# A change to a kernel

A Trainium2 kernel in Tile for eight cores. Each change is traced through the code before it is run; then its result is given, and at the end why.

## The inputs

From the reference program:

~~~python
kernel_name = 'mk_adj_resnorm_d2_adj_r2_33b544'
_drawn_inputs = setup_float32
def setup_float32(seed: int=0):
    np.random.seed(seed)
    _w = jnp.asarray
    def _rec_inputs():
        import jax
        import jax.numpy as jnp
        _gk = jax.random.key(0)
        x = -0.000929 + 1 * jax.random.normal(jax.random.fold_in(_gk, 1), (8192, 128), jnp.float32)
        _a = jax.random.bernoulli(jax.random.fold_in(_gk, 2), 0.000244141, (8192, 8192))
        _a = jnp.logical_or(_a, jnp.swapaxes(_a, -1, -2))
        _a = jnp.logical_or(_a, jnp.eye(8192, dtype=bool))
        _af = _a.astype(jnp.float32)
        _af = _af * jax.random.uniform(jax.random.fold_in(_gk, 3), (8192, 8192), jnp.float32, 0.05, 1)
        adj = _af
        return (x, adj)
    x, adj = _rec_inputs()
    def _L0_gnn_setup():
        import jax, jax.numpy as jnp
        import numpy as np
        N = 4096
        IN_DIM = 128
        OUT_DIM = 128
        key = jax.random.key(0)
        k1, k2, k3, k4 = jax.random.split(key, 4)
        X = jax.random.normal(k1, (N, IN_DIM), dtype=jnp.float32)
        A = jax.random.uniform(k2, (N, N), dtype=jnp.float32)
        limit = float(np.sqrt(6.0 / (IN_DIM + OUT_DIM)))
        W = jax.random.uniform(k3, (OUT_DIM, IN_DIM), dtype=jnp.float32, minval=-limit, maxval=limit)
        b = jnp.zeros((OUT_DIM,), dtype=jnp.float32)
        return {'X': X, 'A': A, 'W': W, 'b': b}
    _L0_gnn_all = _L0_gnn_setup()
    _L0_gnn_in = {k: v for k, v in _L0_gnn_all.items() if k in ('W', 'b')}
    del _L0_gnn_all
    def _L1_gnn_setup():
        import jax, jax.numpy as jnp
        import numpy as np
        N = 8192
        F_IN = 128
        F_OUT = 128
        K = 3
        key = jax.random.key(0)
        k1, k2, k3 = jax.random.split(key, 3)
        x = jax.random.normal(k1, (N, F_IN), dtype=jnp.float32)
        L_tilde = jax.random.normal(k2, (N, N), dtype=jnp.float32) / jnp.sqrt(jnp.float32(N))
        weight = jax.random.normal(k3, (K, F_IN, F_OUT), dtype=jnp.float32) * (1.0 / np.sqrt(F_IN))
        bias = jnp.zeros((F_OUT,), dtype=jnp.float32)
        return {'x': x, 'L_tilde': L_tilde, 'weight': weight, 'bias': bias}
    _L1_gnn_all = _L1_gnn_setup()
    _L1_gnn_in = {k: v for k, v in _L1_gnn_all.items() if k in ('weight', 'bias')}
    del _L1_gnn_all
    return {'x': x, 'adj': adj, 'L0_gnn_W': _L0_gnn_in['W'], 'L0_gnn_b': _L0_gnn_in['b'], 'L1_gnn_weight': _L1_gnn_in['weight'], 'L1_gnn_bias': _L1_gnn_in['bias']}
def setup_float32(seed=0):
    import zlib
    import numpy as np
    out = dict(_drawn_inputs(seed))
    spreads = {'L0_gnn_b': (0.0, 0.1), 'L1_gnn_bias': (0.0, 0.335)}
    factors = {}
    for name, (base, spread) in spreads.items():
        noise = np.random.default_rng([zlib.crc32(name.encode()), seed]).standard_normal(out[name].shape)
        drawn = base * np.exp(spread * noise) if base else spread * noise
        out[name] = jnp.asarray(drawn.astype(out[name].dtype))
    for name, factor in factors.items():
        out[name] = (out[name] * factor).astype(out[name].dtype)
    return out
def setup_inputs():
    return {k: jnp.asarray(v).astype(jnp.bfloat16) for k, v in setup_float32(0).items()}
~~~

## The kernel

This version passes the check below.

~~~python
import numpy as np
import concourse.bass as bass
import concourse.tile as tile
from concourse import mybir
BF = mybir.dt.bfloat16
F32 = mybir.dt.float32
AL = mybir.AluOpType
ACTF = mybir.ActivationFunctionType
ENG = mybir.EngineType
ALLC = [list(range(8))]
C8 = ("core_a", "core_b", "hbm")
def input_shard_spec():
    return {"x": (C8, None), "adj": (C8, None)}
def _consts():
    p = np.arange(128)
    sel = (p[:, None] % 32 == np.arange(32)[None, :]).astype(np.float32)
    idn = np.eye(128, dtype=np.float32)
    return np.concatenate([sel, idn], axis=1)
def kernel(tc, ins, outs):
    nc = tc.nc
    x, adj = ins["x"], ins["adj"]
    out = outs[0]
    PSUM = bass.MemoryType.PSUM
    adjv = adj[:, :].rearrange("(t g i e) (q k) -> t e g q i k", t=4, g=4, i=32, e=2, q=4, k=2048)
    xv = x[:, :].rearrange("(t p e) f -> p t (e f)", t=4, p=128, e=2)
    outv = out[:, :].rearrange("(c t p e) f -> t p c (e f)", c=8, t=4, p=128, e=2)
    ctab = nc.inline_tensor(_consts(), name="ctab")
    with (
        tc.sbuf_pool(name="keep", bufs=1) as keep,
        tc.sbuf_pool(name="sm", bufs=4) as sm,
        tc.sbuf_pool(name="big", bufs=2) as big,
        tc.tile_pool(name="acc", bufs=5, space=PSUM) as accp,
        tc.tile_pool(name="aux", bufs=3, space=PSUM) as auxp,
        tc.manual_schedule(engines={ENG.PE}),
    ):
        AT = [keep.tile([128, 32, 128], F32, name=f"at{m}") for m in range(8)]
        ATb = [a[:].bitcast(BF).rearrange("p b (i e) -> p b i e", e=2) for a in AT]
        base = keep.tile([128, 8, 128], F32, name="base")
        P1 = keep.tile([128, 8, 128], F32, name="P1")
        xo = keep.tile([128, 8, 128], BF, name="xo")
        cst = keep.tile([128, 160], F32, name="cst")
        idb = keep.tile([128, 128], BF, name="idb")
        wl0 = keep.tile([128, 128], BF, name="wl0")
        wT0 = keep.tile([128, 128], BF, name="wT0")
        wk = keep.tile([128, 3, 128], BF, name="wk")
        wcat = keep.tile([128, 4, 128], BF, name="wcat")
        b0 = keep.tile([128, 128], BF, name="b0")
        b1 = keep.tile([128, 128], BF, name="b1")
        dinv = keep.tile([128, 8], F32, name="dinv")
        one = keep.tile([128, 1], F32, name="one")
        mhalf = keep.tile([128, 1], F32, name="mhalf")
        eps = keep.tile([128, 1], F32, name="eps")
        sel, idf = cst[:, 0:32], cst[:, 32:160]
        def mms(acc, row, ks, src, first, last):
            t, e = row // 2, row % 2
            n = len(ks)
            for i, (a, m) in enumerate(ks):
                nc.tensor.matmul(
                    acc[t][:, e, :],
                    lhsT=ATb[row][:, 8 * (m // 2) + a, :, m % 2],
                    rhs=src(a, m),
                    start=(first and i == 0 and e == 0),
                    stop=(last and i == n - 1),
                    skip_group_check=True,
                )
        def stats(pre):
            st = sm.tile([128, 6], F32, name="st")
            mv = sm.tile([128, 2], F32, name="mv")
            rs = sm.tile([128, 2], F32, name="rs")
            nc.vector.bn_stats(out=st[:], in_=pre)
            nc.vector.bn_aggr(out=mv[:], in_=st[:])
            nc.scalar.activation(rs[:, 0:1], mv[:, 1:2], ACTF.Sqrt, bias=eps[:])
            nc.vector.reciprocal(out=rs[:, 1:2], in_=rs[:, 0:1])
            return mv, rs
        acc = [accp.tile([128, 2, 128], F32, tag="acc", name="acc") for t in range(4)]
        x1Ts = {}
        def boundary_a(m):
            x1b = big.tile([128, 128], BF, tag="x1b", name="x1b")
            pre = big.tile([128, 128], F32, tag="wpre", name="pre")
            nc.vector.scalar_tensor_tensor(
                out=pre[:], in0=acc[m // 2][:, m % 2, :], scalar=dinv[:, m : m + 1], in1=base[:, m, :],
                op0=AL.mult, op1=AL.add,
            )
            mv, rs = stats(pre[:])
            nc.vector.tensor_scalar(
                out=x1b[:], in0=pre[:], scalar1=mv[:, 0:1], scalar2=rs[:, 1:2], op0=AL.subtract, op1=AL.mult
            )
            px = auxp.tile([128, 128], BF, tag="aux", name="px1")
            nc.tensor.transpose(px[:], x1b[:], idb[:])
            x1Ts[m] = big.tile([128, 128], BF, tag="x1T", name="x1T")
            nc.vector.tensor_copy(out=x1Ts[m][:], in_=px[:])
        def boundary_b(m):
            pp = auxp.tile([128, 3, 128], F32, tag="aux", name="pp")
            nc.tensor.matmul(pp[:], lhsT=x1Ts[m][:], rhs=wcat[:, 0:3, :], start=True, stop=False, skip_group_check=True)
            nc.tensor.matmul(pp[:, 2, :], lhsT=x1Ts[m][:], rhs=wcat[:, 3, :], start=False, stop=True, skip_group_check=True)
            nc.scalar.copy(xo[:, m, :], pp[:, 0, :])
            nc.scalar.copy(P1[:, m, :], pp[:, 1, :])
            nc.vector.tensor_tensor(out=base[:, m, :], in0=pp[:, 2, :], in1=b1[:], op=AL.add)
        with tc.sbuf_pool(name="ph1", bufs=1) as ph1:
            nat = [ph1.tile([128, 2048], BF, name=f"nat{i}") for i in range(8)]
            Y = [ph1.tile([128, 8, 128], BF, name=f"Y{m}") for m in range(8)]
            junk = P1[:].rearrange("p a f -> p (a f)").bitcast(BF)
            ym = [ph1.tile([128, 128], BF, name=f"ym{m}") for m in range(8)]
            z = ph1.tile([128, 8, 128], F32, name="z")
            nc.scalar.dma_start(out=cst[:], in_=ctab[:, :])
            nc.scalar.dma_start(out=xo[:].rearrange("p (t e) f -> p t (e f)", e=2), in_=xv)
            nc.gpsimd.dma_start(out=wl0[:], in_=ins["L0_gnn_W"][:, :])
            nc.gpsimd.dma_start(out=wk[:], in_=ins["L1_gnn_weight"][:, :, :].rearrange("k f o -> f k o"))
            nc.gpsimd.dma_start(out=b0[:], in_=ins["L0_gnn_b"][:].rearrange("(o f) -> o f", o=1).to_broadcast([128, 128]))
            nc.gpsimd.dma_start(out=b1[:], in_=ins["L1_gnn_bias"][:].rearrange("(o f) -> o f", o=1).to_broadcast([128, 128]))
            nc.vector.memset(one[:], 1.0)
            nc.vector.memset(mhalf[:], -0.5)
            nc.vector.memset(eps[:], 1e-5)
            warm = sm.tile([128, 1], F32, name="warm")
            nc.scalar.activation(warm[:], one[:], ACTF.Sqrt)
            nc.vector.tensor_copy(out=idb[:], in_=idf)
            pw = auxp.tile([128, 128], BF, tag="aux", name="pw")
            nc.tensor.transpose(pw[:], wl0[:], idb[:])
            nc.vector.tensor_copy(out=wT0[:], in_=pw[:])
            for h in range(2):
                px = auxp.tile([128, 4, 128], BF, tag="aux", name="px")
                for j in range(4):
                    nc.tensor.transpose(px[:, j, :], xo[:, 4 * h + j, :], idb[:])
                xT = big.tile([128, 4, 128], BF, tag="w1k", name="xT")
                nc.vector.tensor_copy(out=xT[:], in_=px[:])
                pz = auxp.tile([128, 4, 128], F32, tag="aux", name="pz")
                for j in range(4):
                    nc.tensor.matmul(pz[:, j, :], lhsT=xT[:, j, :], rhs=wT0[:], start=True, stop=True)
                nc.vector.tensor_copy(out=z[:, 4 * h : 4 * h + 4, :], in_=pz[:])
            wd = big.tile([128, 128], F32, tag="wpre", name="wd")
            for d, s in ((0, 2), (1, 1)):
                nc.gpsimd.tensor_copy(out=wcat[:, d, :], in_=wk[:, s, :])
            nc.gpsimd.tensor_tensor(out=wd[:], in0=wk[:, 0, :], in1=wk[:, 2, :], op=AL.subtract)
            nc.gpsimd.tensor_tensor(out=wd[:], in0=wd[:], in1=idf, op=AL.add)
            nc.gpsimd.tensor_copy(out=wcat[:, 2, :], in_=wd[:])
            nc.gpsimd.tensor_tensor(out=wcat[:, 3, :], in0=wd[:], in1=wcat[:, 2, :], op=AL.subtract)
            for m in range(8):
                nc.gpsimd.tensor_tensor(out=base[:, m, :], in0=xo[:, m, :], in1=b0[:], op=AL.add)
            ysrc = lambda a, m: Y[m][:, a, :]
            started = set()
            def blk(r, k):
                mms(acc, r, [(a, k) for a in range(8)], ysrc, first=(r // 2 not in started), last=(k == 7))
                started.add(r // 2)
            def own(m):
                nc.tensor.matmul(
                    acc[m // 2][:, m % 2, :], lhsT=idb[:], rhs=ym[m][:], start=(m // 2 not in started), stop=False,
                    skip_group_check=True,
                )
                started.add(m // 2)
            def load_and_degree(m):
                t, e = m // 2, m % 2
                D = sm.tile([128, 4], F32, name="D")
                for g in range(4):
                    nt = nat[(4 * m + g) % 8]
                    ld = nc.sync.dma_start(out=nt[:], in_=adjv[t, e, g])
                    loads.append(ld.ins)
                    if len(loads) > AHEAD:
                        tc.add_manual_dep(
                            ld.ins, loads[-1 - AHEAD].name,
                            mybir.DependencyInfo(mybir.DependencyClass.Sync, mybir.DependencyReason.DATA),
                            reason="few loads in flight, so that a broadcast does not queue behind many",
                        )
                    def turn():
                        nc.vector.transpose(
                            out=AT[m][:, :, 32 * g : 32 * g + 32].rearrange("p b (h i) -> p b h i", h=2),
                            in_=nt[:].bitcast(F32).rearrange("p (h b i) -> p b h i", h=2, i=16),
                        )
                    if g == 3:
                        nc.vector.tensor_scalar(
                            out=nt[:], in0=nt[:], scalar1=1.0, scalar2=0.0,
                            op0=AL.mult, op1=AL.add, accum_out=D[:, g : g + 1],
                        )
                    else:
                        nc.scalar.activation(junk, nt[:], ACTF.Copy, accum_out=D[:, g : g + 1])
                    turn()
                pd = auxp.tile([128, 1], F32, tag="aux", name="pd")
                for g in range(4):
                    nc.tensor.matmul(
                        pd[32 * g : 32 * g + 32, :], lhsT=sel, rhs=D[:, g : g + 1], start=True, stop=True,
                        skip_group_check=True,
                    )
                return pd
            def make_y(m, pd):
                dg = sm.tile([128, 4], F32, name="dg")
                di = dinv[:, m : m + 1]
                if m < 7:
                    nc.vector.tensor_scalar(out=dg[:, 0:1], in0=pd[:], scalar1=1.0, scalar2=None, op0=AL.add)
                    nc.gpsimd.tensor_scalar(
                        out=dg[:, 1:2], in0=dg[:, 0:1], scalar1=0.0, scalar2=None, op0=AL.is_equal
                    )
                    nc.gpsimd.tensor_tensor(out=dg[:, 2:3], in0=dg[:, 0:1], in1=dg[:, 1:2], op=AL.add)
                    nc.gpsimd.tensor_tensor(out=dg[:, 3:4], in0=dg[:, 2:3], in1=mhalf[:], op=AL.pow)
                    nc.gpsimd.tensor_tensor(out=di, in0=dg[:, 3:4], in1=dg[:, 1:2], op=AL.subtract)
                    eng = nc.gpsimd
                else:
                    nc.vector.tensor_scalar(
                        out=dg[:, 0:1], in0=pd[:], scalar1=1.0, scalar2=0.0, op0=AL.add, op1=AL.is_equal
                    )
                    nc.vector.scalar_tensor_tensor(
                        out=dg[:, 1:2], in0=pd[:], scalar=1.0, in1=dg[:, 0:1], op0=AL.add, op1=AL.add
                    )
                    nc.vector.reciprocal(out=dg[:, 2:3], in_=dg[:, 1:2])
                    nc.scalar.activation(dg[:, 3:4], dg[:, 2:3], ACTF.Sqrt)
                    nc.vector.tensor_tensor(out=di, in0=dg[:, 3:4], in1=dg[:, 0:1], op=AL.subtract)
                    eng = nc.vector
                eng.tensor_scalar(
                    out=ym[m][:], in0=z[:, m, :], scalar1=di, scalar2=0.0, op0=AL.mult, op1=AL.add
                )
            AHEAD = 3
            loads = []
            hold = {5: 1, 6: 2}
            todo = []
            with tc.collective(replica_groups=ALLC, shared_outs=[y[:] for y in Y], sems=8) as cc:
                for m in range(8):
                    pd = load_and_degree(m)
                    with tc.high_priority():
                        make_y(m, pd)
                        cc.remote_dma_broadcast_einops(
                            Y[m][:], ym[m][:], remote_sem=cc.sems[m], repeat="R (a p) f -> S (R p) a f", sizes={"p": 16}
                        )
                    cc.wait_inc(cc.sems[m], 16, acquire=[Y[m][:]])
                    if m < 7:
                        todo += [(m, k) for k in range(m - 1)]
                        if m:
                            todo += [(r, m - 1) for r in range(m + 1)]
                        todo.append((m, None))
                        n = len(todo) - hold.get(m, 0)
                        for r, k in todo[:n]:
                            own(r) if k is None else blk(r, k)
                        todo = todo[n:]
                for r, k in todo + [(r, 6) for r in range(7)] + [(7, k) for k in range(2)]:
                    own(r) if k is None else blk(r, k)
                own(7)
                for r in range(4):
                    blk(r, 7)
                boundary_a(0)
                blk(4, 7)
                boundary_a(1)
                boundary_b(0)
                blk(5, 7)
                boundary_a(2)
                boundary_b(1)
                blk(6, 7)
                boundary_a(3)
                boundary_b(2)
                for k in range(2, 8):
                    blk(7, k)
                    if k % 2:
                        boundary_b(2 + k // 2)
                        boundary_a(3 + k // 2)
        with tc.sbuf_pool(name="ph2", bufs=1, reuse_waits="tile") as ph2:
            G = [ph2.tile([128, 8, 128], BF, name=f"G{t}") for t in range(8)]
            Q = [ph2.tile([128, 8, 256], BF, name=f"Q{t}") for t in range(4)]
            O = [ph2.tile([128, 8, 256], BF, name=f"O{t}") for t in range(4)]
            gsrc = lambda a, m: G[m][:, a, :]
            qsrc = lambda a, m: Q[m // 2][:, a, (m % 2) * 128 : (m % 2) * 128 + 128]
            acc2 = [accp.tile([128, 2, 128], F32, tag="acc", name="acc") for t in range(4)]
            al8 = lambda k: [(a, k) for a in range(8)]
            with tc.collective(replica_groups=ALLC, shared_outs=[g[:] for g in G], sems=8) as cc:
                def send(m):
                    cc.remote_dma_broadcast_einops(
                        G[m][:], xo[:, m, :], remote_sem=cc.sems[m], repeat="R (a p) f -> S (R p) a f", sizes={"p": 16}
                    )
                    cc.wait_inc(cc.sems[m], 16, acquire=[G[m][:]])
                for m in range(6):
                    send(m)
                for r in range(8):
                    mms(acc2, r, al8(0), gsrc, first=True, last=False)
                    if r == 0:
                        boundary_b(6)
                        send(6)
                    if r == 1:
                        boundary_a(7)
                    if r == 2:
                        boundary_b(7)
                        send(7)
                for k in range(1, 4):
                    for r in range(8):
                        mms(acc2, r, al8(k), gsrc, first=False, last=False)
            with tc.collective(replica_groups=ALLC, shared_outs=[g[:] for g in Q + O], sems=9) as cc:
                for t in range(4):
                    for r in (2 * t, 2 * t + 1):
                        for k in range(4, 8):
                            mms(acc2, r, al8(k), gsrc, first=False, last=(k == 7))
                    qm = big.tile([128, 2, 128], BF, tag="snd", name="qm")
                    nc.vector.scalar_tensor_tensor(
                        out=qm[:], in0=acc2[t][:], scalar=2.0, in1=P1[:, 2 * t : 2 * t + 2, :],
                        op0=AL.mult, op1=AL.add,
                    )
                    cc.remote_dma_broadcast_einops(
                        Q[t][:], qm[:].rearrange("p e f -> p (e f)"), remote_sem=cc.sems[t],
                        repeat="R (a p) f -> S (R p) a f", sizes={"p": 16},
                    )
                    cc.wait_inc(cc.sems[t], 16, acquire=[Q[t][:]])
                acc3 = [accp.tile([128, 2, 128], F32, tag="acc", name="acc") for t in range(4)]
                for k in range(4):
                    for r in range(8):
                        mms(acc3, r, al8(k), qsrc, first=(k == 0), last=False)
                def finish(rows, sem):
                    t = rows[0] // 2
                    om = big.tile([128, 2, 128], BF, tag="snd", name="om")
                    e0, e1 = rows[0] % 2, rows[-1] % 2 + 1
                    for r in rows:
                        pre = big.tile([128, 128], F32, tag="wpre", name="pre")
                        nc.vector.tensor_tensor(out=pre[:], in0=acc3[t][:, r % 2, :], in1=base[:, r, :], op=AL.add)
                        mv, rs = stats(pre[:])
                        nc.vector.tensor_scalar(
                            out=om[:, r % 2, :], in0=pre[:], scalar1=mv[:, 0:1], scalar2=rs[:, 1:2],
                            op0=AL.subtract, op1=AL.mult,
                        )
                    cc.remote_dma_broadcast_einops(
                        O[t][:, :, 128 * e0 : 128 * e1], om[:, e0:e1, :].rearrange("p e f -> p (e f)"),
                        remote_sem=sem, repeat="R p f -> S p R f",
                    )
                    cc.wait_inc(sem, 16, acquire=[O[t][:, :, 128 * e0 : 128 * e1]])
                for t in range(4):
                    for r in (2 * t, 2 * t + 1):
                        for k in range(4, 8):
                            mms(acc3, r, al8(k), qsrc, first=False, last=(k == 7))
                        if t == 3:
                            finish([r], cc.sems[4 + r - 3 if r == 7 else 7])
                    if t < 3:
                        finish([2 * t, 2 * t + 1], cc.sems[4 + t])
                    nc.sync.dma_start(out=outv[t], in_=O[t][:])
~~~

## The check

Each version is built for the chip and then run in the instruction-level simulator with its race detector on. The run must end, and the outputs must be finite and agree with the reference within bounds. A version can fail by a data race, a semaphore race, a deadlock, NaN or inf, wrong values, a read of memory that it has not written, or a refusal by the build. The simulator fills memory that was never written with NaN and refuses most reads of bytes that still belong to an earlier tile. Tile gives a tile its slot at its first write; tiles of one tag take their slots in the order in which the code first writes them, while other ready work may be reordered; a deadlock over slots is found when the kernel is built. The race detector takes semaphore waits and drains, with what follows from them, as order. Queue order serves between TensorE's matmuls and transposes, except in the row-tile case below; on another engine it does not order a compute instruction's write after an earlier compute instruction's read, whatever the distance. It also counts as data races, when nothing orders them, two engines on one PSUM bank and 32-partition quadrant, reads included; two matmuls from different row tiles of one tiling mode into one bank and quadrant; and two Pool instructions in which different Q7 cores both read or both write the same 16 partitions, the cores being counted from each operand's start partition. A wait on an engine's compute instruction covers its earlier compute instructions. Most reads of SBUF or PSUM bytes last written under another tensor's name are refused, padding included.

## Change 1, to the kernel above

~~~diff
--- before.py
+++ after.py
@@ -31,7 +31,7 @@
         tc.sbuf_pool(name="big", bufs=2) as big,
         tc.tile_pool(name="acc", bufs=5, space=PSUM) as accp,
         tc.tile_pool(name="aux", bufs=3, space=PSUM) as auxp,
-        tc.manual_schedule(engines={ENG.PE}),
+        tc.manual_schedule(engines={ENG.PE, ENG.DVE, ENG.Activation}),
     ):
         AT = [keep.tile([128, 32, 128], F32, name=f"at{m}") for m in range(8)]
         ATb = [a[:].bitcast(BF).rearrange("p b (i e) -> p b i e", e=2) for a in AT]
@@ -74,22 +74,31 @@
             return mv, rs
         acc = [accp.tile([128, 2, 128], F32, tag="acc", name="acc") for t in range(4)]
         x1Ts = {}
-        def boundary_a(m):
-            x1b = big.tile([128, 128], BF, tag="x1b", name="x1b")
+        def b_norm(m):
             pre = big.tile([128, 128], F32, tag="wpre", name="pre")
             nc.vector.scalar_tensor_tensor(
                 out=pre[:], in0=acc[m // 2][:, m % 2, :], scalar=dinv[:, m : m + 1], in1=base[:, m, :],
                 op0=AL.mult, op1=AL.add,
             )
-            mv, rs = stats(pre[:])
+            st = sm.tile([128, 6], F32, name="st")
+            mv = sm.tile([128, 2], F32, name="mv")
+            rs = sm.tile([128, 2], F32, name="rs")
+            nc.vector.bn_stats(out=st[:], in_=pre[:])
+            nc.vector.bn_aggr(out=mv[:], in_=st[:])
+            nc.scalar.activation(rs[:, 0:1], mv[:, 1:2], ACTF.Sqrt, bias=eps[:])
+            x1Ts[m] = (pre, mv, rs)
+        def b_turn(m):
+            pre, mv, rs = x1Ts[m]
+            nc.vector.reciprocal(out=rs[:, 1:2], in_=rs[:, 0:1])
+            x1b = big.tile([128, 128], BF, tag="x1b", name="x1b")
             nc.vector.tensor_scalar(
                 out=x1b[:], in0=pre[:], scalar1=mv[:, 0:1], scalar2=rs[:, 1:2], op0=AL.subtract, op1=AL.mult
             )
             px = auxp.tile([128, 128], BF, tag="aux", name="px1")
             nc.tensor.transpose(px[:], x1b[:], idb[:])
             x1Ts[m] = big.tile([128, 128], BF, tag="x1T", name="x1T")
-            nc.vector.tensor_copy(out=x1Ts[m][:], in_=px[:])
-        def boundary_b(m):
+            nc.scalar.copy(x1Ts[m][:], px[:])
+        def b_mix(m):
             pp = auxp.tile([128, 3, 128], F32, tag="aux", name="pp")
             nc.tensor.matmul(pp[:], lhsT=x1Ts[m][:], rhs=wcat[:, 0:3, :], start=True, stop=False, skip_group_check=True)
             nc.tensor.matmul(pp[:, 2, :], lhsT=x1Ts[m][:], rhs=wcat[:, 3, :], start=False, stop=True, skip_group_check=True)
@@ -172,19 +181,20 @@
                         )
                     else:
                         nc.scalar.activation(junk, nt[:], ACTF.Copy, accum_out=D[:, g : g + 1])
-                    turn()
+                    if 4 * m + g < 31:
+                        turn()
                 pd = auxp.tile([128, 1], F32, tag="aux", name="pd")
                 for g in range(4):
                     nc.tensor.matmul(
                         pd[32 * g : 32 * g + 32, :], lhsT=sel, rhs=D[:, g : g + 1], start=True, stop=True,
                         skip_group_check=True,
                     )
-                return pd
+                return pd, turn
             def make_y(m, pd):
                 dg = sm.tile([128, 4], F32, name="dg")
                 di = dinv[:, m : m + 1]
                 if m < 7:
-                    nc.vector.tensor_scalar(out=dg[:, 0:1], in0=pd[:], scalar1=1.0, scalar2=None, op0=AL.add)
+                    nc.scalar.activation(dg[:, 0:1], pd[:], ACTF.Identity, bias=one[:])
                     nc.gpsimd.tensor_scalar(
                         out=dg[:, 1:2], in0=dg[:, 0:1], scalar1=0.0, scalar2=None, op0=AL.is_equal
                     )
@@ -212,13 +222,15 @@
             todo = []
             with tc.collective(replica_groups=ALLC, shared_outs=[y[:] for y in Y], sems=8) as cc:
                 for m in range(8):
-                    pd = load_and_degree(m)
+                    pd, turn = load_and_degree(m)
                     with tc.high_priority():
                         make_y(m, pd)
                         cc.remote_dma_broadcast_einops(
                             Y[m][:], ym[m][:], remote_sem=cc.sems[m], repeat="R (a p) f -> S (R p) a f", sizes={"p": 16}
                         )
                     cc.wait_inc(cc.sems[m], 16, acquire=[Y[m][:]])
+                    if m == 7:
+                        turn()
                     if m < 7:
                         todo += [(m, k) for k in range(m - 1)]
                         if m:
@@ -228,26 +240,23 @@
                         for r, k in todo[:n]:
                             own(r) if k is None else blk(r, k)
                         todo = todo[n:]
-                for r, k in todo + [(r, 6) for r in range(7)] + [(7, k) for k in range(2)]:
+                for r, k in todo + [(r, 6) for r in range(7)]:
                     own(r) if k is None else blk(r, k)
+                rest = [(7, k) for k in range(8)]
+                for i in range(9):
+                    if i < 7:
+                        blk(i, 7)
+                        b_norm(i)
+                    if i >= 2:
+                        blk(*rest.pop(0))
+                    if i >= 3:
+                        b_mix(i - 3)
+                    if i >= 2:
+                        b_turn(i - 2)
                 own(7)
-                for r in range(4):
-                    blk(r, 7)
-                boundary_a(0)
-                blk(4, 7)
-                boundary_a(1)
-                boundary_b(0)
-                blk(5, 7)
-                boundary_a(2)
-                boundary_b(1)
-                blk(6, 7)
-                boundary_a(3)
-                boundary_b(2)
-                for k in range(2, 8):
-                    blk(7, k)
-                    if k % 2:
-                        boundary_b(2 + k // 2)
-                        boundary_a(3 + k // 2)
+                blk(*rest.pop(0))
+                b_norm(7)
+                b_mix(6)
         with tc.sbuf_pool(name="ph2", bufs=1, reuse_waits="tile") as ph2:
             G = [ph2.tile([128, 8, 128], BF, name=f"G{t}") for t in range(8)]
             Q = [ph2.tile([128, 8, 256], BF, name=f"Q{t}") for t in range(4)]
@@ -262,17 +271,14 @@
                         G[m][:], xo[:, m, :], remote_sem=cc.sems[m], repeat="R (a p) f -> S (R p) a f", sizes={"p": 16}
                     )
                     cc.wait_inc(cc.sems[m], 16, acquire=[G[m][:]])
-                for m in range(6):
+                for m in range(7):
                     send(m)
                 for r in range(8):
-                    mms(acc2, r, al8(0), gsrc, first=True, last=False)
-                    if r == 0:
-                        boundary_b(6)
-                        send(6)
+                    mms(acc2, r, al8(0), gsrc, first=(r % 2 == 0), last=False)
                     if r == 1:
-                        boundary_a(7)
-                    if r == 2:
-                        boundary_b(7)
+                        b_turn(7)
+                    if r == 3:
+                        b_mix(7)
                         send(7)
                 for k in range(1, 4):
                     for r in range(8):
~~~

### Trace

1. The hunks, in order.
   - `manual_schedule` grows from PE to PE, DVE and Activation.
   - `boundary_a` splits into `b_norm` (acc bank read; tags `wpre`, `st`, `mv`, `rs`) and `b_turn` (`x1b`, `aux`, `x1T`). The PSUM copy of `px` moves to ScalarE. `boundary_b` becomes `b_mix`.
   - `turn()` is skipped for load 31, and the function returns `pd, turn`.
   - `make_y` for m < 7 writes `dg[:, 0:1]` with a ScalarE Identity and bias `one`.
   - Row 7's last `turn()` runs after the broadcast of `ym[7]`.
   - The phase 1 tail becomes a nine-trip skewed loop over `blk`, `b_norm`, `b_mix`, `b_turn`.
   - Phase 2 sends seven tiles first, then places `b_turn(7)`, `b_mix(7)` and `send(7)`. `first` becomes `(r % 2 == 0)`.

2. Late `turn`. It closes over `nt`, `g` and `m` of the call that defined it. After the loop of `load_and_degree(7)`, g = 3 and `nt = nat[31 % 8] = nat[7]`. The guard `4 * m + g < 31` skips exactly that one trip, and `if m == 7: turn()` runs it once. Does any matmul read `AT[7]` columns 96..127 before that? In trip m = 7 the `todo` branch is not taken, and the first `blk(7, 0)` stands in the tail at i = 2, after the write in code. Both g = 3 readers of `nat[7]` stay behind the load that fills it. This place closes.

3. New operands. `nc.scalar.activation(dg[:, 0:1], pd[:], ACTF.Identity, bias=one[:])` reads an fp32 PSUM column and an SBUF [128,1] bias written by `nc.vector.memset(one[:], 1.0)`. The result is pd + 1, as before. `nc.scalar.copy(x1Ts[m][:], px[:])` reads bf16 PSUM and writes SBUF; the Trainium skill's PSUM page allows ScalarE reads of any dtype at an element-aligned address. Neither is illegal for its engine.

4. The `first` argument in phase 2. `mms` uses `start=(first and i == 0 and e == 0)`, so for odd r the argument had no effect earlier and has none now. Even r still starts its bank. The values are equal.

5. `rest` by count. Trips i = 2..8 pop seven items, (7,0) to (7,6). After `own(7)` the last pop gives (7,7). Row 7 therefore gets all eight blocks and its own term before `b_norm(7)`. Bank 3 was started by rows 6 and 7 earlier through `started`, so nothing is cleared. Rows 0 to 6 get k = 7 in trips 0 to 6. The sums are complete.

6. The skewed loop, calls in code order:
   - i = 0: `blk(0,7)`, `b_norm(0)`.
   - i = 1: `blk(1,7)`, `b_norm(1)`.
   - i = 2: `blk(2,7)`, `b_norm(2)`, `blk(7,0)`, `b_turn(0)`.
   - i = 3: `blk(3,7)`, `b_norm(3)`, `blk(7,1)`, `b_mix(0)`, `b_turn(1)`.
   - i = 8: `blk(7,6)`, `b_mix(5)`, `b_turn(6)`.

   Does each tag have enough slots for the new lifetimes? `sm` has 4: `mv` and `rs` of m = 0, 1, 2 are live together at i = 2, which is three, and at i = 3 `b_norm(3)` writes after `b_turn(0)`. They fit.

7. `x1T` and `x1b` in `big`, 2 slots. `b_turn(1)` writes `x1T` after `b_mix(0)` has read `x1T(0)`, so one or two are live. They fit. `aux` with 3 slots holds `px` and `pp` one after the other; in code order each tile's readers come before the fourth allocation after it. They fit too.

8. `wpre` in `big`. The pool is `tc.sbuf_pool(name="big", bufs=2)`, unchanged by the diff. Who uses the tag? First `wd`, whose last read is the subtraction into `wcat[:, 3, :]` on GpSimd, early in phase 1; then `pre` of each row.
   - `b_norm(0)` first writes `pre(0)` with `scalar_tensor_tensor`: one slot.
   - `b_norm(1)` first writes `pre(1)`: the other slot, once `wd` is gone.
   - `b_norm(2)` first writes `pre(2)`: it needs the slot of `pre(0)` or `pre(1)`.

   When is `pre(0)` free? `b_norm(0)` reads it in `bn_stats`, but its last reader is `nc.vector.tensor_scalar(out=x1b[:], in0=pre[:], ...)` in `b_turn(0)`, which i = 2 calls after `b_norm(2)`. `pre(1)` is read last in `b_turn(1)`, at i = 3, later still.

9. Could the scheduler run `b_turn(0)` ahead of `b_norm(2)`? Under the old list, with only PE manual, DVE work could be reordered and this would resolve. The new list is `engines={ENG.PE, ENG.DVE, ENG.Activation}`, so VectorE keeps the written order. On VectorE, `scalar_tensor_tensor` of `b_norm(2)` stands before `reciprocal` and `tensor_scalar` of `b_turn(0)`. The first waits for a slot that only the last releases. That is a cycle within one engine's queue, and no timing changes it: three live `pre` tiles are needed at i = 2, and there are two slots.

10. Does the old order show the same depth? `boundary_a(m)` wrote and finished `pre` in one call, so in written order one was live at a time and two slots sufficed. The split with a lag of two is what raises the need to three.

11. Remaining places. The bank sharing of rows 2t and 2t+1, with `b_norm(2t)` reading while `blk(2t+1, 7)` writes, is ordered by Tile's tracking of the same bank. In phase 2, `send(6)` follows `b_mix(6)`, which writes `xo[:, 6, :]`, and `send(7)` follows `b_mix(7)`. `x1Ts[7]` holds the tuple across the phases, and its tiles live in outer pools. Nothing here fails sooner.

12. Weighing. The values, operands and coverage of blocks hold. The `wpre` cycle at `b_norm(2)` is certain on every schedule that respects the manual VectorE order, and slots are assigned while the kernel is built, so it should be met before any simulated access. The forecast is a deadlock over the two `wpre` slots. The remaining doubt is only how strictly the manual list fixes the order, since its code is not printed.

Verdict before the run: it deadlocks (chance of passing: 4 in 100).

### Result

The version deadlocked.

~~~text
concourse.bass_interp.DeadlockException: Deadlock detected!
Tile pre_880 (needed by I-881, InstTensorScalarPtr from kernel.py::79) is waiting for a slot of tag 'wpre' of pool 'big' (bufs=2); all of that tag's slots are held by pre_848, pre_864.
If the tiles on a line above must be live at the same time, raise bufs= for their tag or give some of them another tag.
Core 0, ins I-885, InstBNStats from kernel.py::86 deadlocked waiting for instruction I-881, InstTensorScalarPtr from kernel.py::79 to complete in instruction I-885
Core 0, ins I-886, InstBNStatsAggregate from kernel.py::87 deadlocked waiting for instruction I-885, InstBNStats from kernel.py::86 to complete in instruction I-886
Core 0, ins I-887, InstActivation from kernel.py::88 deadlocked waiting for instruction I-886, InstBNStatsAggregate from kernel.py::87 to complete in instruction I-887
Core 0, ins I-896, InstReciprocal from kernel.py::92 deadlocked waiting for instruction I-886, InstBNStatsAggregate from kernel.py::87 to start in instruction I-896
Core 0, ins I-898, InstTensorScalarPtr from kernel.py::94 deadlocked waiting for instruction I-896, InstReciprocal from kernel.py::92 to complete in instruction I-898
Core 0, ins I-900, InstMatmult from kernel.py::98 deadlocked waiting for instruction I-898, InstTensorScalarPtr from kernel.py::94 to complete in instruction I-900
Core 0, ins I-902, InstTensorCopy from kernel.py::100 deadlocked waiting for instruction I-900, InstMatmult from kernel.py::98 to complete in instruction I-902
Core 0, ins I-902, InstTensorCopy from kernel.py::100 deadlocked waiting for instruction I-887, InstActivation from kernel.py::88 to start in instruction I-902
Core 0, ins I-903, InstMatmult from kernel.py::58 deadlocked waiting for instruction I-881, InstTensorScalarPtr from kernel.py::79 to complete in instruction I-903
Core 0, ins I-903, InstMatmult from kernel.py::58 deadlocked waiting for 
~~~

## Trying a fix

Steps 8 and 9 found this fault. `pre_880` is the tile of `b_norm(2)`; `pre_848` and `pre_864` are those of `b_norm(0)` and `b_norm(1)`. I-881 waits for a slot that I-898 of `b_turn(0)`, behind it on VectorE, would free. Odd rows can borrow tag `w1k`, idle since `xT`.

~~~diff
--- before.py
+++ after.py
@@ -76,5 +76,5 @@
         x1Ts = {}
         def b_norm(m):
-            pre = big.tile([128, 128], F32, tag="wpre", name="pre")
+            pre = big.tile([128, 128], F32, tag="w1k" if m % 2 else "wpre", name="pre")
             nc.vector.scalar_tensor_tensor(
                 out=pre[:], in0=acc[m // 2][:, m % 2, :], scalar=dinv[:, m : m + 1], in1=base[:, m, :],
~~~

Each tag now takes every second row. `b_norm(m)` reuses the slot of row m - 4, whose last read stands in trip m - 2, so two slots per tag suffice. `w1k` slots hold 1024 bytes and `pre` needs 512, so SBUF does not grow. `mv` and `rs` have four slots for three live tiles, and `x1b`, `x1T` and `aux` drain in written order. The remaining risk is a hidden second fault of the fixed order on ScalarE or VectorE. Chance of passing: 87 in 100.

The patched version passed the check.

The run confirms that two tags of two slots carry the skewed rows, and that no second fault was hidden behind the first; the patched version was not run on a chip. The patch cures the fault for the check and gives up no part of the change. `finish` writes and last reads each `pre` in one trip of its loop, so its `wpre` tiles need no mending. That two slots per tag are the fewest was not tested.

## Why change 1 failed

The rule comes from the message: a first write waits while all slots of its tag are held. When both run on one engine whose order is fixed, the instruction that releases a slot must therefore stand before the first write that needs it; when they run on different engines, the release must not wait, directly or through others, for that write.

In the passing kernel, `boundary_a` wrote and last read `pre` in one call, so in written order a slot always came free before the next row needed it.

On a chip. The build stops while the instructions are being ordered, so no program exists and nothing reaches a chip.

The trace in hindsight. Steps 8 and 9 decided it: the two `wpre` slots, and VectorE's written order with `b_norm(2)` before `b_turn(0)`.

Step 5 is false in "Bank 3 was started by rows 6 and 7 earlier": `todo` through m = 6 holds no row 7, so row 6 alone started it.

Step 7's bound "before the fourth allocation after it" should be the third, since `aux` has three slots; the readers still come in time.

The step 9 remark that with the old list "this would resolve" is not run.

The failing run settles step 12's doubt about the manual order: I-896 waits for I-886 to start. The patched version passed with the same manual list.

To carry over. When a routine is split into skewed stages and the order of an engine that runs them is fixed, count the tiles of each tag live between the first write in one stage and the last read in the other, and compare with `bufs`.
